# A change to a kernel

A Trainium2 kernel in raw Bass. Each change is traced through the code before it is run; then its result is given, and at the end why.

## The inputs

From the reference program:

~~~python
kernel_name = 'mk_seq_preln_d1_jaxref_r4_ae8c2d'
_drawn_inputs = setup_inputs
def setup_inputs(seed: int=0):
    np.random.seed(seed)
    _w = jnp.asarray
    def _L0_attn_setup():
        import jax, jax.numpy as jnp
        import numpy as np
        B, N, DIM, H = (2, 512, 256, 16)
        DH = DIM // H
        SCALE = DH ** (-0.5)
        def _rotary_emb(n, d, dtype):
            inv_freq = 1.0 / 10000.0 ** (jnp.arange(0, d, 2, dtype=jnp.float32) / d)
            freqs = jnp.outer(jnp.arange(n, dtype=jnp.float32), inv_freq)
            return jnp.concatenate([freqs, freqs], axis=-1).astype(dtype)
        def _rotate_half(x):
            x1, x2 = jnp.split(x, 2, axis=-1)
            return jnp.concatenate([-x2, x1], axis=-1)
        def _apply_rotary(freqs, t):
            return t * jnp.cos(freqs) + _rotate_half(t) * jnp.sin(freqs)
        key = jax.random.key(seed)
        ks = jax.random.split(key, 4)
        x = jax.random.normal(ks[0], (B, N, DIM), dtype=jnp.float32)
        Wq = jax.random.normal(ks[1], (DIM, DIM), dtype=jnp.float32) * DIM ** (-0.5)
        Wkv = jax.random.normal(ks[2], (DIM, DIM), dtype=jnp.float32) * DIM ** (-0.5)
        Wout = jax.random.normal(ks[3], (DIM, DIM), dtype=jnp.float32) * DIM ** (-0.5)
        bout = jnp.zeros((DIM,), dtype=jnp.float32)
        return {'x': x, 'Wq': Wq, 'Wkv': Wkv, 'Wout': Wout, 'bout': bout}
    _L0_attn_in = _L0_attn_setup()
    def _L0_ffn_setup():
        import jax, jax.numpy as jnp
        import numpy as np
        B, S, D = (4, 1024, 256)
        DD = 4 * D
        N_EXPERTS = 8
        CAPACITY = 1.0
        LN_EPS = 1e-05
        key = jax.random.key(seed)
        ks = jax.random.split(key, 8)
        s1 = 1.0 / np.sqrt(D)
        s2 = 1.0 / np.sqrt(DD)
        return {'x': jax.random.normal(ks[0], (B, S, D), jnp.float32), 'gate_w': jax.random.normal(ks[1], (N_EXPERTS, D), jnp.float32) * 0.02, 'ln_w': jnp.ones((D,), jnp.float32), 'ln_b': jnp.zeros((D,), jnp.float32), 'fc1s': jax.random.normal(ks[2], (N_EXPERTS, DD, D), jnp.float32) * s1, 'b1s': jax.random.normal(ks[3], (N_EXPERTS, DD), jnp.float32) * s1, 'fc2s': jax.random.normal(ks[4], (N_EXPERTS, D, DD), jnp.float32) * s2, 'b2s': jax.random.normal(ks[5], (N_EXPERTS, D), jnp.float32) * s2}
    _L0_ffn_in = _L0_ffn_setup()
    _d = {'L0_attn_x': _L0_attn_in['x'], 'L0_attn_Wq': _L0_attn_in['Wq'], 'L0_attn_Wkv': _L0_attn_in['Wkv'], 'L0_attn_Wout': _L0_attn_in['Wout'], 'L0_attn_bout': _L0_attn_in['bout'], 'L0_ffn_gate_w': _L0_ffn_in['gate_w'], 'L0_ffn_ln_w': _L0_ffn_in['ln_w'], 'L0_ffn_ln_b': _L0_ffn_in['ln_b'], 'L0_ffn_fc1s': _L0_ffn_in['fc1s'], 'L0_ffn_b1s': _L0_ffn_in['b1s'], 'L0_ffn_fc2s': _L0_ffn_in['fc2s'], 'L0_ffn_b2s': _L0_ffn_in['b2s']}
    _x0 = _d['L0_attn_x']
    _d['L0_attn_x'] = jax.random.normal(jax.random.fold_in(jax.random.key(seed), 1), (8, 1024, 256), dtype=_x0.dtype)
    del _x0
    return _d
def setup_inputs(seed=0):
    import zlib
    import numpy as np
    out = dict(_drawn_inputs(seed))
    spreads = {'L0_attn_bout': (0.0, 0.1), 'L0_ffn_ln_w': (1.0, 0.6), 'L0_ffn_ln_b': (0.0, 0.8)}
    factors = {'L0_ffn_b1s': 8.0, 'L0_ffn_b2s': 8.0}
    for name, (base, spread) in spreads.items():
        noise = np.random.default_rng([zlib.crc32(name.encode()), seed]).standard_normal(out[name].shape)
        drawn = base * np.exp(spread * noise) if base else spread * noise
        out[name] = jnp.asarray(drawn.astype(out[name].dtype))
    for name, factor in factors.items():
        out[name] = (out[name] * factor).astype(out[name].dtype)
    return out
~~~

## The kernel

This version passes the check below. Parts that the changes do not touch are left out, as marked.

~~~python
from contextlib import ExitStack
import numpy as np
import concourse.bass as bass
from concourse import mybir
F32 = mybir.dt.float32
BF16 = mybir.dt.bfloat16
I32 = mybir.dt.int32
U32 = mybir.dt.uint32
F32R = mybir.dt.float32r
ALU = mybir.AluOpType
ACT = mybir.ActivationFunctionType
AX = mybir.AxisListType
P = 128
B, N, D = 8, 1024, 256
H, DH = 16, 16
TILES = N // P
TOK = B * N
DC = D // P
HALF = DH // 2
PAIRS = H // 2
NP = B * PAIRS
PARTS = 3
EPS = 1e-5
E, FF = 8, 1024
K = TOK // E
FC = FF // P
# ... lines 27 to 30 left out
    def sb(self, name, shape, dt=F32):
        return self.ctx.enter_context(self.nc.sbuf_tensor(name, shape, dt))
    def ps(self, name, shape, dt=F32):
        return self.ctx.enter_context(self.nc.psum_tensor(name, shape, dt))
    def sem(self, name):
        return self.ctx.enter_context(self.nc.semaphore(name))
# ... lines 37 to 55 left out
def project(nc, x, w_qkv, rot_cos, rot_sin, ident_d, parts_dram, v_dram):
    SEQS = 2
    STEP = SEQS * TILES
    PASSES = B // SEQS
# ... lines 60 to 62 left out
    with ExitStack() as ctx:
# ... lines 64 to 66 left out
        cosb = a.sb("p_cos", [P, TILES, DH])
        sinb = a.sb("p_sin", [P, TILES, DH])
# ... lines 69 to 82 left out
        vaug = a.sb("p_vaug", [P, SEQS, PAIRS, TILES, 2, 2 * DH])
        parts = a.sb("p_parts", [P, SEQS, 4, PARTS, N], BF16)
# ... lines 85 to 115 left out
        def _(sp):
            def load(it, g):
                if past(it):
                    sp.wait_ge(xn_done, it * STEP + ((g + 1) * GROUP - STEP))
                sp.dma_start(xb[:, g * GROUP:(g + 1) * GROUP],
                             x_v[bass.ds(it * GROUPS + g, 1)].rearrange("o p i d -> p (o i) d")).then_inc(x_in[g], 16)
            def store(it, s):
                done = it * STEP + (s + 1) * TILES
                sp.wait_ge(part1_done, done)
                sp.wait_ge(part2_done, done)
                sp.wait_ge(part3_done, done)
                for c in range(4):
                    kind, chunk = c // 2, c % 2
                    for part in range(PARTS):
                        sp.dma_start(
                            parts_dram[bass.ds((it * SEQS + s) * H + chunk * 8, 8), kind, part],
                            parts[:, s, c, part]).then_inc(parts_out[s], 16)
                sp.wait_ge(vaug_done, done)
                sp.dma_start(v_dram[bass.ds(it * SEQS + s, 1)].rearrange("o r p n -> p (o r) n"),
                             vaug[:, s].rearrange("p r i h e -> p r (i h e)")).then_inc(v_out[s], 16)
            def body(it):
                load(it + 1, 0)
                if past(it):
                    store(it - 1, 1)
                load(it + 1, 1)
                load(it + 1, 2)
                store(it, 0)
# ... lines 143 to 153 left out
            store(PASSES - 2, 1)
            for s in range(SEQS):
                store(PASSES - 1, s)
# ... lines 157 to 160 left out
        def _(dve):
# ... lines 162 to 177 left out
            def cos_product(it, k, n):
# ... lines 179 to 182 left out
                nc.vector.tensor_tensor(t_cos[:, k % 2].rearrange("p (h d) -> p h d", d=DH),
                                        qkv[:, k % 2].rearrange("p (h d) -> p h d", d=DH),
                                        cosb[:, i:i + 1, :].to_broadcast([P, 2 * H, DH]),
# ... lines 186 to 211 left out
        def _(pool):
# ... lines 213 to 219 left out
            def turn(it, k, n):
                i = k % TILES
                src = qkv[:, k % 2].rearrange("p (h d) -> p h d", d=DH)
                ts = t_sin[:].rearrange("p (h d) -> p h d", d=DH)
# ... lines 224 to 248 left out
        def _(act):
            def turned_tokens(it, k, n):
# ... lines 251 to 253 left out
                nc.scalar.copy(xnT[:, k % 2], ps_xT[:, k % 2, 0:DC]).then_inc(xnT_done, 1)
            def projected(it, k, n):
# ... lines 256 to 258 left out
                nc.scalar.copy(qkv[:, k % 2], ps_q[:, k % 2]).then_inc(qkv_done, 1)
            def first_part(it, k, n):
# ... lines 261 to 265 left out
                nc.scalar.copy(parts[:, s, :, 0, i * P:(i + 1) * P], ps_rT[:, k % 2]).then_inc(part1_done, 1)
                nc.scalar.copy(vaug[:, s, :, i, :, 0:DH],
                               rot[:, k % 2, D:2 * D].rearrange("p (r h d) -> p r h d", h=2, d=DH)
                               ).then_inc(vaug_done, 1)
            def second_part(it, k, n):
                s, i = k // TILES, k % TILES
                act.wait_ge(rest_done, n + 1)
                nc.scalar.copy(parts[:, s, :, 1, i * P:(i + 1) * P], rest[:, k % 2]).then_inc(part2_done, 1)
# ... lines 274 to 281 left out
        def _(pe):
            def turn_tokens(it, k, n):
# ... lines 284 to 286 left out
                for c in range(DC):
                    mm = nc.tensor.transpose(ps_xT[:, k % 2, c], xn[:, k % 2, c * P:(c + 1) * P], ident[:])
                mm.then_inc(xT_done, 1)
            def products(it, k, n):
                pe.wait_ge(xnT_done, n + 1)
                if past(n, 2):
                    pe.wait_ge(qkv_done, n - 1)
                for c in range(DC):
                    mm = nc.tensor.matmul(ps_q[:, k % 2], xnT[:, k % 2, c], w[:, c], start=(c == 0), stop=(c == DC - 1))
                mm.then_inc(q_done, 1)
            def turn_back(it, k, n):
                pe.wait_ge(rot_done, n + 1)
                if past(n, 2):
                    pe.wait_ge(rest_done, n - 1)
                for c in range(4):
                    mm = nc.tensor.transpose(ps_rT[:, k % 2, c], rot[:, k % 2, c * P:(c + 1) * P], ident[:])
                mm.then_inc(rT_done, 1)
            def body(it, j):
                for stage, lag in ((turn_tokens, NORM), (products, PROJ), (turn_back, BACK)):
                    tile = flow.at(it, j, lag)
                    if tile:
                        stage(*tile)
            pe.wait_ge(consts_in, 64)
            flow.run(pe, body, BACK)
SLOTS = ((0, 0), (1, 1), (0, 1), (1, 0), (2, 0), (0, 2))
SLOT_ROW = ([0, 16, 32, 48, 64, 80], [64, 80, 96, 112, 0, 16])
MAX_ROW = (96, 32)
MAX_PARTS = 2
def slot_runs(h, kind):
    runs = []
    for row, of in zip(SLOT_ROW[h], SLOTS):
        part = of[kind]
        if runs and runs[-1][0] + runs[-1][2] * DH == row and runs[-1][1] + runs[-1][2] == part:
            runs[-1][2] += 1
        else:
# ... lines 322 to 330 stand in the diff
        identf = a.sb("a_identf", [P, P])
        qb = a.sb("a_q", [P, 3, 2, N], BF16)
        kb = a.sb("a_k", [P, 3, 2, N], BF16)
        vb = a.sb("a_v", [P, 3, TILES, 2, 2 * DH])
        prob = a.sb("a_prob", [P, 4, N])
        mx = a.sb("a_mx", [P, TILES, 2, 2])
        nm = a.sb("a_nm", [P, TILES, 2])
# ... lines 338 to 344 stand in the diff
        set_up = a.sem("a_set_up")
        ident_in = a.sem("a_ident_in")
        identb_set = a.sem("a_identb_set")
# ... lines 348 to 354 stand in the diff
        n1_done = a.sem("a_n1_done")
        n2_done = a.sem("a_n2_done")
        mT_done = a.sem("a_mT_done")
        mrow_done = a.sem("a_mrow_done")
        st_done = a.sem("a_st_done")
        exp_done = a.sem("a_exp_done")
        pv_done = a.sem("a_pv_done")
        evac_done = a.sem("a_evac_done")
        block = ctx.enter_context(nc.Block())
# ... lines 364 to 370 stand in the diff
                self.n = k * 3 + c
                self.buf = c % 3
                self.turn = k + c // 3
            def plus(self, d):
                return Pair(self.k, self.c + d, None if self.p is None else self.p + d)
            def exists(self):
                return self.p is None or self.p < NP
            def first(self):
                return self.p == 0
        def pairs(eng, body):
            body(Pair(0, 0, 0))
            with eng.Fori(0, (NP - 4) // 3) as k:
                for c in range(1, 4):
                    body(Pair(k, c))
            for p in range(NP - 3, NP):
                body(Pair(0, p, p))
        @block.sync
        def _(sp):
            def load(q):
                if not (q.p is not None and q.p < 3):
                    sp.wait_ge(st_done, (q.n - 2) * UNITS)
                for h in range(2):
                    for kind, buf in ((0, qb), (1, kb)):
                        for row, part, parts in slot_runs(h, kind):
                            sp.dma_start(buf[row:row + parts * DH, q.buf, h, :],
# ... lines 396 to 408 stand in the diff
                for h in range(2):
                    sp.dma_start(qb[MAX_ROW[h]:MAX_ROW[h] + MAX_PARTS, q.buf, h, :].rearrange("r (t c) -> r t c", c=P),
                                 mrow[h * rows:(h + 1) * rows, :]).then_inc(m_in, 16)
            def body(q):
# ... lines 413 to 420 stand in the diff
            sp.wait_ge(set_up, 4)
            for p in range(3):
# ... lines 423 to 435 stand in the diff
                    pe.wait_ge(m_in, (q.n + 1) * 32)
                if not (q.first() and u < 3):
                    pe.wait_ge(exp_done, q.n * UNITS + (u - 2))
# ... lines 439 to 457 stand in the diff
                if v == 0:
                    pe.wait_ge(qk_in[q.buf], (q.turn + 1) * 16 * QK_LOADS)
                for h in range(2):
                    rows = slice(64 * h, 64 * h + 64)
                    mm = nc.tensor.matmul(sm[:, slot, h], qb[rows, q.buf, h, qt * P:(qt + 1) * P],
                                          kb[rows, q.buf, h, kc * CHUNK:(kc + 1) * CHUNK], start=True, stop=True)
                mm.then_inc(sm_done, 1)
            def turn_maxima(q):
                pe.wait_ge(n2_done, q.n + 1)
                nc.tensor.transpose(turned, nsplit[:].rearrange("p h s t -> p (h s t)"), identb[:]).then_inc(mT_done, 1)
            def body(q):
# ... lines 469 to 484 stand in the diff
            q0, q1 = Pair(0, 0, 0), Pair(0, 1, 1)
            for v in range(NG):
                if v >= 2:
                    pe.wait_ge(max_done, v - 1)
                maxima(q0, v, v % 2)
# ... lines 490 to 500 stand in the diff
                qt, kc = v // 2, v % 2
                if v == 0 and not q.first():
                    dve.wait_ge(nm_done, q.n)
                dve.wait_ge(sm_done, s + 1)
                nc.vector.tensor_reduce(mx[:, qt, kc, :], sm[:, slot], AX.X, ALU.max,
                                        negate=True).then_inc(max_done, 1)
                if v == NG - 1:
                    if not q.first():
                        dve.wait_ge(n2_done, q.n)
                    dve.wait_ge(max_done, (q.n + 1) * NG)
                    nc.vector.tensor_tensor(nm[:], mx[:, :, 0], mx[:, :, 1], ALU.min).then_inc(nm_done, 1)
            def body(q):
                for g in range(NG):
                    ahead = q.plus(1) if g < NG // 2 else q.plus(2)
                    if ahead.exists():
                        reduce(ahead, (g + NG // 2) % NG, q.n * NG + AHEAD + g, g % 2)
            nc.vector.memset(qb[:].bitcast(U32), 0).then_inc(set_up, 1)
            nc.vector.memset(kb[:].bitcast(U32), 0).then_inc(set_up, 1)
            nc.vector.memset(zero[:], 0.0).then_inc(set_up, 1)
            dve.wait_ge(set_up, 3)
            nc.vector.memset(kb[MAX_ROW[0]:MAX_ROW[0] + MAX_PARTS, :, 0], 1.0).then_inc(identb_set, 1)
            nc.vector.memset(kb[MAX_ROW[1]:MAX_ROW[1] + MAX_PARTS, :, 1], 1.0).then_inc(set_up, 1)
            dve.wait_ge(ident_in, 16)
            nc.vector.tensor_copy(identb[:], identf[:]).then_inc(identb_set, 1)
            for v in range(NG):
                reduce(Pair(0, 0, 0), v, v, v % 2)
            for v in range(NG // 2):
                reduce(Pair(0, 1, 1), v, NG + v, v % 2)
            pairs(dve, body)
        @block.gpsimd
        def _(pool):
            def split(q):
                part = [nsplit[:, :, s, :].rearrange("p h t -> p t h") for s in range(MAX_PARTS)]
                pool.wait_ge(nm_done, q.n + 1)
                if not q.first():
                    pool.wait_ge(mT_done, q.n)
                nc.gpsimd.tensor_tensor(part[0], nm[:], zero[:], ALU.add).then_inc(n1_done, 1)
                pool.wait_ge(n1_done, q.n + 1)
                nc.gpsimd.tensor_tensor(part[1], nm[:], part[0], ALU.subtract).then_inc(n2_done, 1)
            pool.wait_ge(set_up, 4)
            pairs(pool, split)
        @block.scalar
        def _(act):
            def exp(q, g, ic):
# ... lines 545 to 558 stand in the diff
                    act.wait_ge(m_in, q.n * 32)
                nc.scalar.copy(mrow[:], turned).then_inc(mrow_done, 1)
# ... lines 561 to 578 stand in the diff
    PASSES = B // SEQS
    GROUP = 2
    PROJ, STAT, NORM, TURN, LOGITS, NORM2, BACK, CENTRE, SHARE = 3, 4, 7, 8, 9, 11, 11, 12, 13
    LGROUP = 4
    with ExitStack() as ctx:
        a = Alloc(nc, ctx)
        ident = a.sb("f_ident", [P, P])
        w = a.sb("f_w", [P, DC, D])
        wg = a.sb("f_wg", [P, DC, E])
        bo = a.sb("f_bo", [PARTS, D])
        bo_rest = a.sb("f_bo_rest", [PARTS, D])
        bo_part = a.sb("f_bo_part", [PARTS, PARTS, D], BF16)
        bo_rows = a.sb("f_bo_rows", [PARTS, D], BF16)
        ones = a.sb("f_ones", [PARTS, P], BF16)
        mhalf = a.sb("f_mhalf", [P, GROUP])
        epsb = a.sb("f_epsb", [P, GROUP])
        ahead = a.sb("f_ahead", [P, 1])
        den = a.sb("f_den", [P, B, P])
        rden = a.sb("f_rden", [P, B, P])
        num = a.sb("f_num", [P, SEQS, DC, N])
        rrep = a.sb("f_rrep", [P, SEQS, DC, N])
        o = a.sb("f_o", [P, SEQS, DC, N])
        xb = a.sb("f_x", [P, STEP, D])
        x2 = a.sb("f_x2", [P, STEP, D])
        xf = a.sb("f_xf", [P, STEP, D])
        tab = a.sb("f_tab", [P, STEP, ROW])
        stats = a.sb("f_stats", [P, 2, STEP, 6])
        mv = a.sb("f_mv", [P, 2, STEP, 2])
        veps = a.sb("f_veps", [P, 2, STEP])
        rstd = a.sb("f_rstd", [P, 2, STEP])
        xfT = a.sb("f_xfT", [P, 2, DC, P])
        lT = a.sb("f_lT", [E, 2, LGROUP * P])
        lmax = a.sb("f_lmax", [P, TILES])
        lcen = a.sb("f_lcen", [P, TILES, E])
        lexp = a.sb("f_lexp", [P, TILES, E])
# ... lines 614 to 618 left out
        ps_l = a.ps("f_ps_l", [P, 2, 512])
        consts_in = a.sem("f_consts_in")
        set_up = a.sem("f_set_up")
        den_in = [a.sem("f_den_in_first"), a.sem("f_den_in_others")]
        rden_out = [a.sem("f_rden_out_first"), a.sem("f_rden_out_others")]
        num_in = [a.sem(f"f_num_in{s}") for s in range(SEQS)]
        x_in = [a.sem(f"f_x_in{s}") for s in range(SEQS)]
        out_out = [a.sem(f"f_out_out{s}") for s in range(SEQS)]
        tab_out = [a.sem(f"f_tab_out{s}") for s in range(SEQS)]
        bias_done = a.sem("f_bias_done")
        rden_done = a.sem("f_rden_done")
        o_done = a.sem("f_o_done")
        y_done = a.sem("f_y_done")
        x2_done = a.sem("f_x2_done")
        stats_done = [a.sem(f"f_stats_done{v}") for v in range(2)]
        mv_done = [a.sem(f"f_mv_done{v}") for v in range(2)]
        veps_done = [a.sem(f"f_veps_done{v}") for v in range(2)]
        rstd_done = [a.sem(f"f_rstd_done{v}") for v in range(2)]
        xf_done = a.sem("f_xf_done")
        xT_done = a.sem("f_xT_done")
        xfT_done = a.sem("f_xfT_done")
        logits_done = a.sem("f_logits_done")
        lT_done = a.sem("f_lT_done")
        back_done = a.sem("f_back_done")
        yn_done = a.sem("f_yn_done")
        base_done = a.sem("f_base_done")
        lmax_done = a.sem("f_lmax_done")
        lcen_done = a.sem("f_lcen_done")
        lexp_done = a.sem("f_lexp_done")
        lsum_done = a.sem("f_lsum_done")
        lrec_done = a.sem("f_lrec_done")
        gate_done = a.sem("f_gate_done")
        scores_done = a.sem("f_scores_done")
        block = ctx.enter_context(nc.Block())
        x_v = x.rearrange("b (i p) d -> b p i d", p=P)
# ... lines 654 to 660 stand in the diff
        def tiles_of(s):
            return slice(s * TILES, (s + 1) * TILES)
        @block.sync
        def _(sp):
            def load_num(it, s):
                b = it * SEQS + s
# ... lines 667 to 674 stand in the diff
                b = it * SEQS + s
                for ch in range(DC):
                    sp.dma_start(rrep[:, s, ch],
                                 rden_dram[one(b), ch * 64:(ch + 1) * 64].rearrange("o (k q) n -> (o k) (q n)", q=TILES)
                                 .unsqueeze(1).to_broadcast([2 * HC, DH, N])).then_inc(num_in[s], 16)
            def load_x(it, s):
                if past(it):
                    sp.wait_ge(x2_done, it * STEP + (s + 1 - SEQS) * TILES)
                sp.dma_start(xb[:, tiles_of(s)], x_v[one(it * SEQS + s)].rearrange("o p i d -> p (o i) d")
# ... lines 684 to 690 stand in the diff
                sp.wait_ge(base_done, it * STEP + (s + 1) * TILES)
                sp.dma_start(out_v[one(it * SEQS + s)].rearrange("o p i d -> p (o i) d"), x2[:, tiles_of(s)]
                             ).then_inc(out_out[s], 16)
            def store_tab(it, s):
                done = it * STEP + (s + 1) * TILES
                sp.wait_ge(yn_done, done)
                sp.wait_ge(scores_done, done)
                sp.dma_start(table_v[one(it * SEQS + s)].rearrange("o p i e -> p (o i) e"), tab[:, tiles_of(s)]
                             ).then_inc(tab_out[s], 16)
            def body(it):
                load_num(it + 1, 0)
                load_rrep(it + 1, 0)
                if past(it):
                    store_tab(it - 1, 0)
                    store_out(it - 1, 1)
                load_x(it + 1, 0)
                load_num(it + 1, 1)
                load_rrep(it + 1, 1)
                if past(it):
                    store_tab(it - 1, 1)
                store_out(it, 0)
                load_x(it + 1, 1)
            load_den(0)
            load_num(0, 0)
            sp.wait_ge(rden_done, 1)
            store_rden(0)
            sp.dma_start(bo[:], b_out.rearrange("(o n) -> o n", o=1).to_broadcast([PARTS, D])).then_inc(consts_in, 16)
            sp.dma_start(ident[:], ident_d).then_inc(consts_in, 16)
            sp.dma_start(w[:], w_out.rearrange("(c p) n -> p c n", p=P)).then_inc(consts_in, 16)
            sp.dma_start(wg[:], w_gate).then_inc(consts_in, 16)
            sp.wait_ge(rden_out[0], 16)
            load_rrep(0, 0)
            load_x(0, 0)
            for b in range(1, B):
                load_den(b)
# ... lines 726 to 735 left out
            last = PASSES - 1
            store_tab(last - 1, 0)
            store_out(last - 1, 1)
            store_tab(last - 1, 1)
            for s in range(SEQS):
                store_out(last, s)
                store_tab(last, s)
# ... lines 743 to 746 left out
        def _(pool):
            def divide(it, k, n):
                s = k // TILES
                pool.wait_ge(num_in[s], 16 * NUM_LOADS * (it + 1))
                if past(n, STEP):
                    pool.wait_ge(y_done, n - TILES)
                for ch in range(DC):
                    nc.gpsimd.tensor_tensor(o[:, s, ch], num[:, s, ch], rrep[:, s, ch], ALU.mult).then_inc(o_done, 1)
# ... lines 755 to 779 left out
        def _(dve):
# ... lines 781 to 788 left out
            def statistics(v, buf, made, it, k, n):
                dve.wait_ge(made, n + 1)
                nc.vector.bn_stats(stats[:, v, k], buf[:, k]).then_inc(stats_done[v], 1)
# ... lines 792 to 817 left out
            def share(it, k, n):
# ... lines 819 to 825 left out
                nc.vector.tensor_tensor(gate[:, bass.ds(it * STEP + s * TILES, TILES), :], lexp[:],
# ... lines 827 to 843 left out
            def body(it, j):
                if isinstance(it, int) and it == 0 and 1 <= j < B:
                    dve.wait_ge(den_in[1], 16 * (B - 1))
# ... lines 847 to 871 left out
            dve.wait_ge(den_in[0], 16)
# ... lines 873 to 876 left out
        def _(act):
            def turned(it, k, n):
# ... lines 879 to 881 left out
                nc.scalar.copy(xfT[:, k % 2], ps_xT[:, k % 2, 0:DC]).then_inc(xfT_done, 1)
            def turned_logits(it, k, n):
# ... lines 884 to 887 left out
                nc.scalar.copy(lT[:, (k // LGROUP) % 2], ps_lT[0:E, (k // LGROUP) % 2]).then_inc(lT_done, 1)
# ... lines 889 to 894 left out
            def scores(it, k, n):
# ... lines 896 to 899 left out
                nc.scalar.copy(tab[:, tiles_of(s), D:ROW], gate[:, bass.ds(it * STEP + s * TILES, TILES), :]
                               ).then_inc(scores_done, TILES)
            def body(it, j):
                tile = flow.at(it, j, TURN)
                if tile:
                    turned(*tile)
# ... lines 906 to 914 left out
        def _(pe):
            def project_tile(it, k, n):
# ... lines 917 to 921 left out
                for ch in range(DC):
                    nc.tensor.matmul(ps_y[:, k % 2, 0:D], o[:, s, ch, i * P:(i + 1) * P], w[:, ch],
                                     start=(ch == 0), stop=False)
                nc.tensor.matmul(ps_y[:, k % 2, 0:D], ones[:], bo_rows[:], start=False, stop=True).then_inc(y_done, 1)
            def turn(it, k, n):
# ... lines 927 to 929 left out
                for c in range(DC):
                    mm = nc.tensor.transpose(ps_xT[:, k % 2, c], xf[:, k, c * P:(c + 1) * P], ident[:])
                mm.then_inc(xT_done, 1)
            def logits(it, k, n):
# ... lines 934 to 938 left out
                for c in range(DC):
                    mm = nc.tensor.matmul(ps_lT[0:E, (k // LGROUP) % 2, i * P:(i + 1) * P], wg[:, c], xfT[:, k % 2, c],
                                          start=(c == 0), stop=(c == DC - 1))
                mm.then_inc(logits_done, 1)
            def turn_back(it, k, n):
# ... lines 944 to 947 left out
                for t in range(LGROUP):
                    i = k % TILES + 1 - LGROUP + t
                    mm = nc.tensor.matmul(ps_l[:, s, i * E:(i + 1) * E], lT[:, (k // LGROUP) % 2, t * P:(t + 1) * P],
                                          ident[0:E, 0:E], start=True, stop=True)
                mm.then_inc(back_done, 1)
# ... lines 953 to 966 left out
def choose(nc, gate, consts, places_hi, places_lo):
    GROUP = TOK // 16
    GC = GROUP // P
    with ExitStack() as ctx:
# ... lines 971 to 973 left out
        before = a.sb("c_before", [P, P])
# ... lines 975 to 1002 left out
        turned = a.sem("c_turned")
# ... lines 1004 to 1008 left out
        def _(sp):
            for buf, name in ((ident, "ident"), (same, "same"), (before, "before"), (bits, "bits")):
                sp.dma_start(buf[:], consts[name]).then_inc(consts_in, 16)
        @block.tensor
        def _(pe):
            pe.wait_ge(consts_in, 64)
            pe.wait_ge(grouped, GC)
            for c in range(GC):
                mm = nc.tensor.transpose(ps_t[:, c], by_group[:, c].rearrange("p e g -> p (e g)"), ident[:])
            mm.then_inc(turned, 1)
# ... lines 1019 to 1030 left out
            for c in range(GC):
                mm = nc.tensor.transpose(ps_p[:, c], marked[:, c * P:(c + 1) * P], ident[:])
            mm.then_inc(turned, 1)
        @block.vector
        def _(dve):
# ... lines 1036 to 1041 left out
            dve.wait_ge(turned, 1)
            nc.vector.tensor_copy(score[:], ps_t[:].rearrange("p c n -> p (c n)")).then_inc(step, 1)
            SET_UP, EACH = 3, LEVELS + 3
            with dve.Fori(0, ROUNDS) as r:
                done = r * EACH + SET_UP
                dve.wait_ge(step, done)
                nc.vector.tensor_tensor(cand[:].bitcast(I32), bits[:, bass.ds(r, 1), :].rearrange("p o l -> p (o l)"),
# ... lines 1049 to 1085 left out
            dve.wait_ge(turned, 2)
# ... lines 1087 to 1097 left out
def experts(nc, table, consts, fc1, fc2, b1, b2, ln_w, ln_b, places_hi, places_lo, out):
    TT = TOK // P
    KT = K // P
    HK = KT // 2
    WIDE = HK * P
    with ExitStack() as ctx:
# ... lines 1104 to 1154 left out
        turned = a.sem("e_turned")
# ... lines 1156 to 1176 left out
        def group_of(buf, g):
            return buf[:, g % FC, (g // FC) * WIDE:(g // FC + 1) * WIDE]
# ... lines 1179 to 1187 left out
        def _(sp):
            def load(e, k):
                if past(e):
                    sp.wait_ge(w1_low_done, e)
                sp.dma_start(w1[:], fc1[bass.ds(e, 1)].rearrange("o (c p) f -> p (o c) f", p=P)).then_inc(w1_in, 16)
                if past(e, 2):
                    sp.wait_ge(gelu_done, HG * (e - 1))
                sp.dma_start(b1b[:, k], b1[bass.ds(e, 1)].rearrange("o p f -> (o p) f")).then_inc(w1_in, 16)
                if past(e):
                    sp.wait_ge(w2_low_done, e)
                sp.dma_start(w2[:], fc2[bass.ds(e, 1)].rearrange("o (c p) d -> p (o c) d", p=P)).then_inc(w2_in, 16)
                if past(e, 2):
                    sp.wait_ge(biased_done, KT * (e - 1))
                sp.dma_start(b2b[:, k], b2[bass.ds(e, 1)].to_broadcast([P, D])).then_inc(w2_in, 16)
            for buf, src in ((ident, consts["ident"]), (iota, consts["iota"]), (tile_no, consts["tile_no"]),
                             (row_no, consts["row_no"]), (lnw, ln_w), (lnb, ln_b)):
                sp.dma_start(buf[:], src).then_inc(consts_in, 16)
# ... lines 1205 to 1211 left out
        def _(dve):
            def begin_list(e):
                if past(e):
                    dve.wait_ge(onehots_done, ONEHOTS * e)
                nc.vector.tensor_copy(hi[:], places_hi[:, bass.ds(e, 1)].rearrange("p o t -> p (o t)")).then_inc(cur_done, 1)
                nc.vector.tensor_copy(lo[:], places_lo[:, bass.ds(e, 1)].rearrange("p o t -> p (o t)")).then_inc(cur_done, 1)
# ... lines 1218 to 1240 left out
            def affine(e, k, h):
# ... lines 1242 to 1244 left out
                for c, n, part in half:
                    dve.wait_ge(turned, n + 1)
# ... lines 1247 to 1257 left out
                if h == 1:
                    for g in range(2):
                        dve.wait_ge(gathered[g], 16 * HK * (e + 1))
                    nc.vector.tensor_copy(wk[:, k], y[:, :, bass.ds(e + D, 1)].rearrange("p t o -> p (t o)")
# ... lines 1262 to 1320 left out
        def _(pool):
# ... lines 1322 to 1325 left out
            def gather(e, k, first):
                pool.wait_ge(idx_done, e + 1)
                if past(e):
                    pool.wait_ge(turned, GROUPS * e)
                    pool.wait_ge(wk_done, e)
                carry_waits(first)
                for i in range(KT):
                    nc.gpsimd.indirect_dma_start(
                        out=y[:, i], out_offset=None, in_=table,
                        in_offset=bass.IndirectOffsetOnAxis(ap=idx[:, k, i:i + 1], axis=0)).then_inc(gathered[i // HK], 16)
# ... lines 1336 to 1338 left out
            def step(e, k, follow):
# ... lines 1340 to 1347 left out
                for i in range(KT):
                    pool.wait_ge(ob_done, KT * e + i + 1)
                    carry_waits((KT + 1) * e + 1 + min(follow, 1) + i)
                    nc.gpsimd.indirect_dma_start(
                        out=out_rows, out_offset=bass.IndirectOffsetOnAxis(ap=idx[:, k, i:i + 1], axis=0),
# ... lines 1353 to 1358 left out
        def _(act):
            def step(e, k, follow):
                for g in range(HG):
# ... lines 1362 to 1370 left out
                    nc.scalar.copy(group_of(hT_high, g), hT[:, g % 4]).then_inc(hT_high_done, 1)
            each(act, step)
        @block.tensor
        def _(pe):
            def list_tokens(e):
# ... lines 1376 to 1378 left out
                for t in range(TT):
                    mm = nc.tensor.matmul(ps_i[:, 0:2 * KT], at_lo[:, t], number[:, t].rearrange("p v k -> p (v k)"),
                                          start=(t == 0), stop=(t == TT - 1))
                mm.then_inc(listed, 1)
            def turn(e, h):
                pe.wait_ge(gathered[h], 16 * HK * (e + 1))
                for c in range(DC):
                    if past(e) or h > 0:
                        pe.wait_ge(yT_done, GROUPS * e + h * DC + c - 1)
                    for i in range(HK):
                        mm = nc.tensor.transpose(ps_y[:, c, i * P:(i + 1) * P],
                                                 y[:, h * HK + i, c * P:(c + 1) * P], ident[:])
                    mm.then_inc(turned, 1)
            def one_pass(to, weights, moving, first, last):
                return nc.tensor.matmul(to, weights, moving, start=first, stop=last)
            def hidden(e, k, groups):
                for g in groups:
# ... lines 1396 to 1401 left out
                    for c in range(DC):
                        one_pass(ps_h[:, g % 3], w1_high[:, c, fs], yT_high[:, c, cols], c == 0, False)
                        one_pass(ps_h[:, g % 3], w1_high[:, c, fs], yT_low[:, c, cols], False, False)
                        mm = one_pass(ps_h[:, g % 3], w1_low[:, c, fs], yT_high[:, c, cols], False, c == DC - 1)
                    mm.then_inc(h_done, 1)
            def outputs(e, k, tiles):
                for i in tiles:
                    cols = slice(i * P, (i + 1) * P)
                    if past(e) or i >= 2:
                        pe.wait_ge(biased_done, KT * e + i - 1)
                    for f in range(FC):
                        one_pass(ps_o[:, i % 2, 0:D], hT_high[:, f, cols], w2_high[:, f], f == 0, False)
                        one_pass(ps_o[:, i % 2, 0:D], hT_high[:, f, cols], w2_low[:, f], False, False)
                        mm = one_pass(ps_o[:, i % 2, 0:D], hT_low[:, f, cols], w2_high[:, f], False, f == FC - 1)
                    mm.then_inc(o_done, 1)
            def step(e, k, follow):
                pe.wait_ge(w1_low_done, e + 1)
                hidden(e, k, range(0, LISTED_AT))
                if follow > 0:
                    list_tokens(e + 1)
                hidden(e, k, range(LISTED_AT, HG))
                pe.wait_ge(w2_low_done, e + 1)
                pe.wait_ge(hT_low_done, HG * e + FC)
                outputs(e, k, range(0, HK))
                pe.wait_ge(hT_low_done, HG * (e + 1))
                for h, tiles in ((0, range(HK, HK + 2)), (1, range(HK + 2, KT))):
                    if follow > 0:
                        turn(e + 1, h)
                    outputs(e, k, tiles)
            pe.wait_ge(consts_in, 16 * 6)
            list_tokens(0)
            for h in range(2):
                turn(0, h)
            each(pe, step)
# ... lines 1436 to 1442 stand in the diff
        a = Alloc(nc, ctx)
        gate = a.sb("gate", [P, TOK // P, E])
        places_hi = a.sb("places_hi", [P, E, TOK // P])
        places_lo = a.sb("places_lo", [P, E, TOK // P])
        project(nc, t["x"], t["w_qkv"], t["rot_cos"], t["rot_sin"], t["ident"], parts, values)
        attend(nc, parts, values.rearrange("b r p n -> (b r) p n"), o, t["ident"])
        finish(nc, t["x"], o, rden, t["w_out"], t["b_out"], t["w_gate"], t["ident"], table, out, gate)
        choose(nc, gate, t, places_hi, places_lo)
        experts(nc, table, t, t["fc1"], t["fc2"], t["b1"], t["b2"], t["ln_w"], t["ln_b"], places_hi, places_lo, out)
def constants():
    i = np.arange(P)
    inv_freq = (1.0 / 10000.0 ** (np.arange(0, DH, 2, dtype=np.float32) / DH)).astype(np.float32)
    angle = np.outer(np.arange(N, dtype=np.float32), inv_freq).astype(np.float32)
    cos, sin = np.cos(angle), np.sin(angle)
    def by_tile(v):
        return v.reshape(TILES, P, DH).transpose(1, 0, 2)
    group = i // DH
    return {
        "ident": np.eye(P, dtype=np.float32),
        "rot_cos": by_tile(np.concatenate([cos, cos], -1)),
        "rot_sin": by_tile(np.concatenate([-sin, sin], -1)),
        "same": (group[:, None] == group[None]).astype(np.float32),
        "before": ((group[:, None] == group[None]) & (i[:, None] < i[None])).astype(np.float32),
        "bits": np.broadcast_to(np.array([[v << (2 * (ROUNDS - 1 - r)) for v in range(LEVELS)]
                                          for r in range(ROUNDS)], np.int32), (P, ROUNDS, LEVELS)),
        "iota": np.broadcast_to(i.astype(np.float32), (P, P)),
        "tile_no": np.broadcast_to(np.arange(TOK // P, dtype=np.float32)[None, :, None], (P, TOK // P, K // P)),
        "row_no": i.astype(np.float32)[:, None],
    }
def layout(L0_attn_x, L0_attn_Wq, L0_attn_Wkv, L0_attn_Wout, L0_attn_bout, L0_ffn_gate_w, L0_ffn_ln_w, L0_ffn_ln_b,
           L0_ffn_fc1s, L0_ffn_b1s, L0_ffn_fc2s, L0_ffn_b2s):
    return {
        "x": L0_attn_x,
        "w_qkv": np.concatenate([L0_attn_Wq, L0_attn_Wkv], axis=1),
# ... lines 1477 to 1486 left out
def kernel(**inputs):
# ... lines 1488 to 1491 left out
    for name, value in {**constants(), **layout(**{n: np.asarray(v) for n, v in inputs.items()})}.items():
        value = np.ascontiguousarray(value)
        arrays[f"in_{name}_dram"] = value
        aps[name] = nc.dram_tensor(f"in_{name}_dram", value.shape, mybir.dt.from_np(value.dtype),
                                   kind="ExternalInput").ap()
    out = nc.dram_tensor("out_0_dram", (B, N, D), F32, kind="ExternalOutput").ap()
# ... lines 1498 to 1500 left out
~~~

## The check

Each version is built for the chip and then run in the instruction-level simulator with its race detector on. The run must end, and the outputs must be finite and agree with the reference within bounds. A version can fail by a data race, a semaphore race, a deadlock, NaN or inf, wrong values, a read of memory that it has not written, or a refusal by the build. The simulator fills memory that was never written with NaN and refuses most reads of bytes that still belong to an earlier tile. The race detector takes semaphore waits and drains, with what follows from them, as order. Queue order serves between TensorE's matmuls and transposes, except in the row-tile case below; on another engine it does not order a compute instruction's write after an earlier compute instruction's read, whatever the distance. It also counts as data races, when nothing orders them, two engines on one PSUM bank and 32-partition quadrant, reads included; two matmuls from different row tiles of one tiling mode into one bank and quadrant; and two Pool instructions in which different Q7 cores both read or both write the same 16 partitions, the cores being counted from each operand's start partition. A wait on an engine's compute instruction covers its earlier compute instructions. Most reads of SBUF or PSUM bytes last written under another tensor's name are refused, padding included.

## Change 1, to the kernel above

~~~diff
--- before.py
+++ after.py
@@ -322,9 +322,10 @@
             runs.append([row, part, 1])
     return runs
 CHUNK = 512
-QUARTER = N // 4
+HALVES = N // CHUNK
 def attend(nc, parts_dram, v_dram, o_dram, ident_d):
     NG = 2 * TILES
+    TURN_AT = 10
     with ExitStack() as ctx:
         a = Alloc(nc, ctx)
         identb = a.sb("a_identb", [P, P], BF16)
@@ -338,7 +339,7 @@
         nsplit = a.sb("a_nsplit", [P, 2, MAX_PARTS, TILES], BF16)
         zero = a.sb("a_zero", [P, TILES, 2])
         mrow = a.sb("a_mrow", [2 * MAX_PARTS * TILES, P], BF16)
-        oraw = a.sb("a_oraw", [P, 2, QUARTER])
+        oraw = a.sb("a_oraw", [P, CHUNK])
         sm = a.ps("a_sm", [P, 2, 2, CHUNK])
         st = a.ps("a_st", [P, 3, CHUNK])
         pv = a.ps("a_pv", [P, CHUNK])
@@ -348,7 +349,7 @@
         qk_in = [a.sem(f"a_qk_in{i}") for i in range(3)]
         v_in = [a.sem(f"a_v_in{i}") for i in range(3)]
         m_in = a.sem("a_m_in")
-        o_out = [a.sem(f"a_o_out{i}") for i in range(2)]
+        o_out = a.sem("a_o_out")
         sm_done = a.sem("a_sm_done")
         max_done = a.sem("a_max_done")
         nm_done = a.sem("a_nm_done")
@@ -364,7 +365,7 @@
         QK_LOADS = sum(len(slot_runs(h, kind)) for h in range(2) for kind in range(2))
         UNITS = 2 * NG
         AHEAD = NG + NG // 2
-        turned = pv[0:2 * MAX_PARTS * TILES, QUARTER:QUARTER + P // 2].bitcast(BF16)
+        turned = sm[0:2 * MAX_PARTS * TILES, 0, 0, 0:P // 2].bitcast(BF16)
         class Pair:
             def __init__(self, k, c, p=None):
                 self.k, self.c, self.p = k, c, p
@@ -396,13 +397,12 @@
                                          parts_dram[bass.ds(q.n * 2 + h, 1), kind, part:part + parts]
                                          .rearrange("o s d n -> (o s d) n")).then_inc(qk_in[q.buf], 16)
                 if not (q.p is not None and q.p < 3):
-                    sp.wait_ge(pv_done, (q.n - 2) * NG)
+                    sp.wait_ge(pv_done, (q.n - 2) * TILES)
                 sp.dma_start(vb[:, q.buf].rearrange("p i h e -> p (i h e)"),
                              v_dram[bass.ds(q.n, 1)].rearrange("o p n -> (o p) n")).then_inc(v_in[q.buf], 16)
-            def store(q, h):
-                sp.wait_ge(evac_done, q.n * 2 + h + 1)
-                sp.dma_start(o_dram[bass.ds(q.n, 1), h].rearrange("o c r n -> (o c r) n"), oraw[:, h]
-                             ).then_inc(o_out[h], 16)
+            def store(q):
+                sp.wait_ge(evac_done, q.n + 1)
+                sp.dma_start(o_dram[bass.ds(q.n, 1)].rearrange("o h c r n -> (o h c r) n"), oraw[:]).then_inc(o_out, 16)
             def max_rows(q):
                 sp.wait_ge(mrow_done, q.n + 1)
                 rows = MAX_PARTS * TILES
@@ -413,8 +413,7 @@
                 if not q.first() and q.plus(2).exists():
                     load(q.plus(2))
                 if not q.first():
-                    store(q.plus(-1), 1)
-                store(q, 0)
+                    store(q.plus(-1))
                 if q.plus(1).exists():
                     max_rows(q.plus(1))
             sp.dma_start(identf[:], ident_d).then_inc(ident_in, 16)
@@ -423,13 +422,12 @@
                 load(Pair(0, p, p))
             max_rows(Pair(0, 0, 0))
             pairs(sp, body)
-            store(Pair(0, NP - 1, NP - 1), 1)
-            for h in range(2):
-                sp.wait_ge(o_out[h], 16 * NP)
+            store(Pair(0, NP - 1, NP - 1))
+            sp.wait_ge(o_out, 16 * NP)
         @block.tensor
         def _(pe):
             def scores(q, g, ic):
-                h, jt = g // TILES, g % TILES
+                jt, h = g // 2, g % 2
                 u = g * 2 + ic
                 slot = (q.c * UNITS + u) % 3
                 if g == 0 and ic == 0:
@@ -439,19 +437,18 @@
                 nc.tensor.matmul(st[:, slot], kb[:, q.buf, h, jt * P:(jt + 1) * P],
                                  qb[:, q.buf, h, ic * CHUNK:(ic + 1) * CHUNK],
                                  start=True, stop=True).then_inc(st_done, 1)
-            def values(q, g):
-                h, jt = g // TILES, g % TILES
-                if g == 0:
+            def values(q, jt):
+                if jt == 0:
                     pe.wait_ge(v_in[q.buf], (q.turn + 1) * 16)
-                if jt == 0 and not (q.first() and g == 0):
-                    pe.wait_ge(evac_done, q.n * 2 + h)
-                if jt == 0 and not (h == 1 and not q.plus(1).exists()):
-                    pe.wait_ge(mrow_done, q.n + 1 + h)
-                pe.wait_ge(exp_done, q.n * UNITS + 2 * g + 2)
-                for c in range(4):
-                    mm = nc.tensor.matmul(pv[32 * c:32 * c + 32, 0:QUARTER], vb[:, q.buf, jt, h, :],
-                                          prob[:, g % 4, c * QUARTER:(c + 1) * QUARTER],
-                                          start=(jt == 0), stop=(jt == TILES - 1))
+                    if not q.first():
+                        pe.wait_ge(evac_done, q.n)
+                pe.wait_ge(exp_done, q.n * UNITS + 4 * jt + 4)
+                for h in range(2):
+                    for ic in range(HALVES):
+                        row = 2 * DH * (h * HALVES + ic)
+                        mm = nc.tensor.matmul(pv[row:row + 2 * DH, :], vb[:, q.buf, jt, h, :],
+                                              prob[:, (2 * jt + h) % 4, ic * CHUNK:(ic + 1) * CHUNK],
+                                              start=(jt == 0), stop=(jt == TILES - 1))
                 mm.then_inc(pv_done, 1)
             def maxima(q, v, slot):
                 qt, kc = v // 2, v % 2
@@ -469,16 +466,19 @@
                 seen = q.n * NG + AHEAD
                 for g in range(NG):
                     scores(q, g, 0)
-                    if g >= 2:
-                        values(q, g - 2)
-                        if g - 2 == TILES - 1 and q.plus(1).exists():
-                            turn_maxima(q.plus(1))
-                    elif not q.first():
-                        values(q.plus(-1), NG + g - 2)
+                    if g % 2 == 1 and g >= 3:
+                        values(q, (g - 3) // 2)
+                    elif g == 1 and not q.first():
+                        values(q.plus(-1), TILES - 1)
+                    if g == TURN_AT and q.plus(1).exists():
+                        pe.wait_ge(max_done, seen + g - 1)
+                        turn_maxima(q.plus(1))
                     scores(q, g, 1)
                     ahead = q.plus(1) if g < NG // 2 else q.plus(2)
                     if ahead.exists():
                         pe.wait_ge(max_done, seen + g - 1)
+                        if g == TURN_AT:
+                            pe.wait_ge(mrow_done, q.n + 2)
                         maxima(ahead, (g + NG // 2) % NG, g % 2)
             pe.wait_ge(set_up, 4)
             pe.wait_ge(identb_set, 1)
@@ -490,11 +490,11 @@
             turn_maxima(q0)
             for v in range(NG // 2):
                 pe.wait_ge(max_done, NG + v - 1)
+                if v == 0:
+                    pe.wait_ge(mrow_done, 1)
                 maxima(q1, v, v % 2)
             pairs(pe, body)
-            last = Pair(0, NP - 1, NP - 1)
-            values(last, NG - 2)
-            values(last, NG - 1)
+            values(Pair(0, NP - 1, NP - 1), TILES - 1)
         @block.vector
         def _(dve):
             def reduce(q, v, s, slot):
@@ -545,14 +545,14 @@
                 u = g * 2 + ic
                 act.wait_ge(st_done, q.n * UNITS + u + 1)
                 if ic == 0 and not (q.first() and g < 4):
-                    act.wait_ge(pv_done, q.n * NG + g - 3)
+                    act.wait_ge(pv_done, q.n * TILES + (g // 2 - 1))
                 nc.scalar.activation(prob[:, g % 4, ic * CHUNK:(ic + 1) * CHUNK], st[:, (q.c * UNITS + u) % 3],
                                      ACT.Exp, scale=DH ** -0.5).then_inc(exp_done, 1)
-            def evacuate(q, h):
-                act.wait_ge(pv_done, q.n * NG + (h + 1) * TILES)
+            def evacuate(q):
+                act.wait_ge(pv_done, (q.n + 1) * TILES)
                 if not q.first():
-                    act.wait_ge(o_out[h], q.n * 16)
-                nc.scalar.copy(oraw[:, h], pv[:, 0:QUARTER]).then_inc(evac_done, 1)
+                    act.wait_ge(o_out, q.n * 16)
+                nc.scalar.copy(oraw[:], pv[:]).then_inc(evac_done, 1)
             def copy_max_rows(q):
                 act.wait_ge(mT_done, q.n + 1)
                 if not q.first():
@@ -561,18 +561,14 @@
             def body(q):
                 for g in range(NG):
                     exp(q, g, 0)
-                    if g == 1 and not q.first():
-                        evacuate(q.plus(-1), 1)
-                    if g == 9:
-                        if q.plus(1).exists():
-                            act.wait_ge(mT_done, q.n + 2)
-                        evacuate(q, 0)
-                        if q.plus(1).exists():
-                            copy_max_rows(q.plus(1))
+                    if g == 2 and not q.first():
+                        evacuate(q.plus(-1))
+                    if g == TURN_AT and q.plus(1).exists():
+                        copy_max_rows(q.plus(1))
                     exp(q, g, 1)
             copy_max_rows(Pair(0, 0, 0))
             pairs(act, body)
-            evacuate(Pair(0, NP - 1, NP - 1), 1)
+            evacuate(Pair(0, NP - 1, NP - 1))
 def finish(nc, x, o_dram, rden_dram, w_out, b_out, w_gate, ident_d, table, out, gate):
     SEQS = 2
     STEP = SEQS * TILES
@@ -654,7 +650,7 @@
         out_v = out.rearrange("b (i p) d -> b p i d", p=P)
         table_v = table.rearrange("(b i p) e -> b p i e", p=P, i=TILES)
         HC = PAIRS // DC
-        NUM_LOADS = DC * 4 + DC
+        NUM_LOADS = DC * HALVES + DC
         flow = Flow(STEP, PASSES)
         def one(v):
             return bass.ds(v, 1)
@@ -667,8 +663,8 @@
                 if past(it):
                     sp.wait_ge(o_done, DC * SEQS * it + DC * (s + 1 - SEQS))
                 for ch in range(DC):
-                    for c in range(4):
-                        sp.dma_start(num[:, s, ch, c * QUARTER:(c + 1) * QUARTER],
+                    for c in range(HALVES):
+                        sp.dma_start(num[:, s, ch, c * CHUNK:(c + 1) * CHUNK],
                                      o_dram[bass.ds(b * PAIRS + ch * HC, HC), :, c, 0:DH, :]
                                      .rearrange("n h r x -> (n h) r x")).then_inc(num_in[s], 16)
             def load_rrep(it, s):
@@ -684,7 +680,7 @@
                              ).then_inc(x_in[s], 16)
             def load_den(b):
                 sp.dma_start(den[:, b], o_dram[bass.ds(b * PAIRS, PAIRS), :, :, DH, :]
-                             .rearrange("n h c (f x) -> (n h c) f x", f=2)).then_inc(den_in[b > 0], 16)
+                             .rearrange("n h c (f x) -> (n h c) f x", x=P)).then_inc(den_in[b > 0], 16)
             def store_rden(b):
                 sp.dma_start(rden_dram[b], rden[:, b]).then_inc(rden_out[b > 0], 16)
             def store_out(it, s):
@@ -1436,7 +1432,7 @@
 def block_kernel(nc, t, out):
     parts = nc.dram_tensor("qkv_parts", (B * H, 2, PARTS, DH, N), BF16).ap()
     values = nc.dram_tensor("values", (B, PAIRS, P, TILES * 2 * 2 * DH), F32).ap()
-    o = nc.dram_tensor("attended", (NP, 2, 4, 2 * DH, N // 4), F32).ap()
+    o = nc.dram_tensor("attended", (NP, 2, HALVES, 2 * DH, CHUNK), F32).ap()
     rden = nc.dram_tensor("reciprocal_denominators", (B, P, P), F32).ap()
     table = nc.dram_tensor("token_table", (TOK, ROW), F32).ap()
     with ExitStack() as ctx:
~~~

### Trace

1. The diff, hunk by hunk.
 - `QUARTER` is dropped and `HALVES` = 2 added; `TURN_AT = 10`.
 - `oraw` becomes [P, 512], and `o_out` becomes one semaphore.
 - `turned` moves from `pv` to `sm[0:32, 0, 0, 0:64]` as BF16.
 - The `vb` load waits on `pv_done` in units of TILES; `store(q)` is one DMA per pair.
 - `scores` uses `jt, h = g // 2, g % 2`. `values(q, jt)` does four matmuls into 32-row strips of `pv`, and its `mrow_done` waits are gone.
 - The PE body moves the values to odd g and turns the maxima at g = 10, with new waits on `max_done` and `mrow_done`. The prologue gains `mrow_done, 1`.
 - ACT: new `pv_done` counts, one `evacuate` at g = 2, `copy_max_rows` at g = 10.
 - `finish`: `NUM_LOADS`, the `num` loads and the `den` view follow the new `attended` shape (NP, 2, 2, 32, 512).

2. PSUM and operands. `sm` is 4 banks, `st` 3 and `pv` 1, 8 in all. `turned` is 32 partitions × 64 fp32 words, or 128 BF16 columns, which fits the transpose of a [128, 32] input. It lies in the bank of slot 0, h 0, quadrant 0. In `values`, `row` is 0, 32, 64, 96 and N = 512 fills exactly one bank, the limit that the Trainium skill's PSUM page gives. The four groups share the `pv` bank but sit in four quadrants, and by the same page `start` clears only bank × quadrant, so none erases another's bits. All use 128 contraction rows, so one row tile.

3. Is `prob` overwritten too early? ACT waits `pv_done, q.n * TILES + (g // 2 - 1)`. At g = 4 that is 8n+1: values jt 0, which read slots 0 and 1. At g = 2 it is 8n: the previous pair's jt 7, slots 2 and 3. At g = 0 it is 8n-1: jt 6, slots 0 and 1. `values` waits `exp_done` 32n + 4jt + 4, so groups 2jt and 2jt+1 are both written. Closed.

4. Can these waits make a cycle? At g = 3 the PE issues `scores(q, 3, 0)` (u = 6, needs exp count 4), then `values(q, 0)` needs exp count 4 and `evac_done` n. ACT evacuates q-1 after `exp(q, 2, 0)`, which needs `pv_done` 8n, issued by the PE at g = 1. exp g = 4 needs jt 0, issued at g = 3. The middle trip g = 9 issues jt 3, and exp g = 10 needs 8n+4, met. No cycle.

5. `pv` and `oraw`. Evacuation of q waits 8(n+1) on `pv_done`; the next write of `pv` waits `evac_done`. ACT waits `o_out` 16n before rewriting `oraw`, and n stores have been issued by then, since `store(q-1)` waits only on `evac_done` n. At the end, `o_out` 16·64 matches 64 stores. Closed. The `vb` load of pair n waits 8(n-2), all values of pair n-3, the last user of that buffer.

6. The turned maxima in slot 0, first trip q = 0. `seen` = 24. Body step g issues maxima number 24+g (from 0). Before the turn the PE waits `max_done` 24+10-1 = 33: reduces 0 to 32, so step 8, the last use of slot 0, is read. Step 9 is in slot 1, other banks. ACT copies after `mT_done`, and the PE waits `mrow_done` q.n+2 = 2 before maxima 10 rewrites slot 0. ACT has then done copies for pairs 0 and 1, so 2 is reached. In the prologue `turn_maxima(q0)` waits `n2_done` 1, which follows all 16 reduces of pair 0, and `mrow_done, 1` protects the copy. No race or bank conflict here on these trips.

7. Does the ACT copy come through at g = 10? It follows `exp(q, 10, 0)`, which needs the score issued just before the turn. The turn needs `n2_done` n+2, from `nm` of pair q+1, which DVE writes at its g = 7 (v = 15). Closed for middle trips. The `mrow` DMA into `qb` waits `mrow_done`, and the next copy waits `m_in`.

8. Last trips of the turn. `pairs` runs pair 0, then n = 1 to 60 in the `Fori` (20 trips × 3), then 61, 62, 63. The turn's condition is `q.plus(1).exists()`, but from g = 8 on maxima and reduces run for `q.plus(2)`. Do the counts agree when only q+1 exists? For q = 61, q+2 = 63 exists: the wait is 976+24+9 = 1009, reachable.

9. For q = 62, `q.plus(1)` is 63, which exists, so the PE executes `pe.wait_ge(max_done, seen + g - 1)` with seen = 62·16 + 24 = 1016 and g = 10: the value is 1025.
 How high does `max_done` go? Its only increment is the `tensor_reduce` in `reduce`. The DVE prologue gives 16 + 8 = 24. Pairs 0 to 61 give 16 each, 992. Pair 62 gives 8, for g < 8 with ahead = 63; at g ≥ 8 ahead = 64 does not exist. Pair 63 gives none. The total is 24 + 992 + 8 = 1024, which is 64 pairs × 16.
 So 1025 is never reached.

10. Could something else lift the count or skip the wait? The `nm` operation increments `nm_done`. `Pair(0, 62, 62)` has n = 62, by `self.n = k * 3 + c`, and p = 62 is a plain integer, so `exists()` compares 63 < 64. The older wait inside `if ahead.exists()` stops at g = 7 for this pair, with value 1022, and was satisfiable; the new one is outside that guard. The PE stops before the transpose. ACT then waits on `mT_done` 64 in `copy_max_rows`, SP on `mrow_done` 64, and nothing releases them.

11. `finish`, briefly. `row = 32 * (h * 2 + ic)` matches the `(o h c r)` store. The `den` source becomes [32, 4, 128], 16384 elements for a [128, 128] destination, the same flat order as the old [64, 2, 128]. `num` takes 2 × 2 loads of 4·2·16 = 128 partitions × 512, plus 2 for `rrep`: `NUM_LOADS` = 6. Consistent, though never reached.

12. Weighing. No race, bad operand or wrong index was found ahead of pair 62. The unreachable wait of step 9 does not depend on the schedule: pair 62's turn asks for 1025 increments where 1024 exist. The forecast is a hang near the end of `attend`.

Verdict before the run: it deadlocks (chance of passing: 2 in 100).

### Result

The version deadlocked.

~~~text
DeadlockException: Deadlock detected!
simulate(): machine quiescent with 5 timeline(s) still parked — deadlock:
  The program has branches, so an instruction said to be still to come may never run.
  Core 0: PE is stuck at I-3910 (EventSemaphore, just before kernel.py:464): a_max_done (Sem140) is 1024 and must be >= 1025. Everything found on this core that adds to it has run; DVE I-4442 (TensorReduce, kernel.py:505) is the last in program order.
  Core 0: ACT is stuck at I-5257 (EventSemaphore, just before kernel.py:560): a_mT_done (Sem144) is 63 and must be >= 64. PE I-3911 (Matmult, kernel.py:464) would add 1, but comes 1 instruction after I-3910, where PE is stuck.
  Core 0: DVE is stuck at I-5382 (EventSemaphore, just before kernel.py:865): barrier_Pool_Activation_PE_DVE_SP_release (Sem97) is 0 and must be >= 1. PL I-5387 (EventSemaphore, just before kernel.py:750) would add 4, but comes 1 instruction after I-5386, where PL is stuck; 3 more instructions would add to it.
  Core 0: PL is stuck at I-5386 (EventSemaphore, just after kernel.py:539): barrier_Pool_Activation_PE_DVE_SP_gather (Sem96) is 1 and must be >= 4. SP I-5383 (Drain, just before kernel.py:682) would add 1, but comes 5 instructions after I-2605, where SP is stuck; 14 more instructions would add to it.
  Core 0: SP is stuck at I-2605 (DMACopy, kernel.py:410): a_mrow_done (Sem145) is 63 and must be >= 64. ACT I-5258 (TensorCopy, kernel.py:560) would add 1, but comes 1 instruction after I-5257, where ACT is stuck.
~~~

## Trying a fix

Step 9 holds: PE is stuck at `a_max_done` 1024, needing 1025, in pair 62's turn; ACT and SP (`a_mT_done`, `a_mrow_done` 63 of 64) follow. The wait is needed only where `q.plus(2)` has maxima; otherwise `n2_done` 64 already follows all 1024 reduces.

~~~diff
--- before.py
+++ after.py
@@ -472,5 +472,6 @@
                         values(q.plus(-1), TILES - 1)
                     if g == TURN_AT and q.plus(1).exists():
-                        pe.wait_ge(max_done, seen + g - 1)
+                        if q.plus(2).exists():
+                            pe.wait_ge(max_done, seen + g - 1)
                         turn_maxima(q.plus(1))
                     scores(q, g, 1)
~~~

Pairs 0 to 61 keep their wait. In pair 62 the transpose waits `n2_done` 64, which comes after `nm_done` 64 and so after `max_done` 1024, so slot 0 has been read. No later maxima rewrite `sm`, so the skipped `mrow_done` wait is not missed. The remaining risk is a fault in the last pair or in the new `attended` views of `finish`, which the failed run never reached; their counts and shapes agree on recount. Chance of passing: 90 in 100.

The patched version passed the check.

The pass confirms that the wait could go for pair 62 and that no second fault stopped the run; the patched version was not run on a chip. The patch cures the fault and adds no order. It gives up no overlap and no part of the change. For pair 62 the order of the transpose after the reads of `sm` now rests on `n2_done` alone. Another mend would cap the count there at `seen + NG // 2`.

## Why change 1 failed

A wait above the total of all the increments that the program can make is never met; this follows from the code's arithmetic. Before the change, the `max_done` wait in the PE body stood only under `if ahead.exists()`, the same condition as the reduces that it counts, and `turned` lay in `pv`, so the turn needed no such wait. A chip would hang too (not run); the Trainium skill's hang page lists unsatisfiable semaphore waits as a cause.

The trace in hindsight. Step 9 decided it, and step 10 named the later waits correctly; both hold. The result shows that the run got as far as pair 62. The patched version's pass settles, for the simulator, the remaining checks of `pv`, `prob`, `turned` and the `finish` layout in steps 2 to 7 and 11.

To carry over. When a wait is added in a software-pipelined loop, check that on every trip where it runs, the increments that it counts are made by then or can still come. Total those increments over the last trips, where look-ahead work by one pair and by two pairs stops at different places.
